# Selective state-space scan, layer norm, gated feed-forward and second norm

A Trainium2 kernel in raw Bass, and a series of changes to it. Each change is traced through the code, then its result is given.

The kernel runs a selective scan over four batch rows and, one round later, applies layer norm, a gated feed-forward and a second layer norm to the same row. In each of the 16 slots of a round that scans, GpSimd forms `dBx`, the scalar engine forms `dA`, the vector engine scans into `h`, the tensor engine transposes `h` into the two `H` banks, and the vector engine adds the result into `acc`. The feed-forward work for the previous row fills the gaps: gate and up products go to the four banks of `F`, Silu results and products pass through `sh`, and `hp` holds a high and a low fp16 part for the down product. `sh` also serves as `dt_next`, the time steps of the next row. Every order between engines comes from counting semaphores, of which `h_set` and `hl_set` start at 2 to stand for two free buffers.

## The inputs

The reference program's inputs, by name, type and shape:

~~~text
L0_attn_x: float32 [4, 512, 512]
L0_attn_A_log: float32 [512, 16]
L0_attn_D: float32 [512]
L0_attn_x_proj_w: float32 [48, 512]
L0_attn_dt_proj_w: float32 [512, 16]
L0_attn_dt_proj_b: float32 [512]
L0_ffn_gate_wq: int32 [1792, 512]
L0_ffn_gate_scale: float32 [1792]
L0_ffn_up_wq: int32 [1792, 512]
L0_ffn_up_scale: float32 [1792]
L0_ffn_down_wq: int32 [512, 1792]
L0_ffn_down_scale: float32 [512]
~~~

## The kernel

This version passes the check below.

~~~python
import concourse.bass as bass
from concourse import mybir
from contextlib import ExitStack
P = 128
BATCH, SEQ, D = 4, 512, 512
TC, KC = SEQ // P, D // P
NS, RK = 16, 16
XR = RK + 2 * NS
INTER = 1792
OT = INTER // P
SLOTS = NS
EPS = 1e-5
X_UP = 2048.0
W_MAX = 128.0
H_BOUND = (1.02 * D * W_MAX) ** 2
H_TOP = 60000.0
fp32, fp16, i32 = mybir.dt.float32, mybir.dt.float16, mybir.dt.int32
ALU = mybir.AluOpType
ACT = mybir.ActivationFunctionType
AXX = mybir.AxisListType.X
ds = bass.ds
def build(nc, x_d, xc_d, A_log, Dw, xproj, dtw, dt_b, wg, gs, wu, us, wd, dscale, identity, out):
    ctx = ExitStack()
    with ctx:
        def sb(name, shape, dt=fp32):
            return ctx.enter_context(nc.sbuf_tensor(name, shape, dt))
        def sem(name):
            return ctx.enter_context(nc.semaphore(name))
        ident = sb("ident", [P, P])
        A = sb("A", [P, KC, NS])
        D1 = sb("D1", [P, D])
        ds_bc = sb("ds_bc", [P, D])
        xw = sb("xw", [P, KC, XR])
        dtw_sb = sb("dtw_sb", [RK + 1, D])
        gs_sb = sb("gs_sb", [P, OT])
        us_sb = sb("us_sb", [P, OT])
        small = sb("small", [P, 5])
        gu = sb("gu", [P, OT])
        neg_half = sb("neg_half", [P, TC])
        wg16 = sb("wg16", [P, KC, INTER], fp16)
        wu16 = sb("wu16", [P, KC, INTER], fp16)
        wd16 = sb("wd16", [P, OT, D], fp16)
        x_tok = sb("x_tok", [P, TC, D])
        x_chan = sb("x_chan", [P, KC, SEQ])
        dt_chan = sb("dt_chan", [P, KC, SEQ])
        u_chan = sb("u_chan", [P, KC, SEQ])
        C_next = sb("C_next", [P, TC, NS])
        C_cur = sb("C_cur", [P, TC, NS])
        acc = sb("acc", [P, TC, D])
        x2 = sb("x2", [P, TC, D])
        ybuf = sb("ybuf", [P, TC, D])
        st = sb("st", [P, TC, 6])
        mv = sb("mv", [P, TC, 2])
        rstd = sb("rstd", [P, TC])
        st2 = sb("st2", [P, 6])
        mv2 = sb("mv2", [P, 2])
        ve2 = sb("ve2", [P, TC])
        nm2 = sb("nm2", [P, TC])
        rstd2 = sb("rstd2", [P, TC])
        nmr2 = sb("nmr2", [P, TC])
        Bb = sb("Bb", [P, 4, SEQ])
        dBx = sb("dBx", [P, 2, KC, SEQ])
        dA = sb("dA", [P, 2, KC, SEQ])
        h = sb("h", [P, 2, KC, SEQ])
        xh = sb("xh", [P, KC, SEQ], fp16)
        xl = sb("xl", [P, KC, SEQ], fp16)
        sh = sb("sh", [P, 4, SEQ])
        hp = sb("hp", [P, 2, OT, SEQ], fp16)
        stage = hp[:].rearrange("p a b c -> p (a b c)").bitcast(i32)
        dt_next = sh
        xh32 = xh[:].rearrange("p a b -> p (a b)").bitcast(fp32).rearrange("p (a b) -> p a b", a=2)
        xl32 = xl[:].rearrange("p a b -> p (a b)").bitcast(fp32).rearrange("p (a b) -> p a b", a=2)
        e_sp, t_sp = [xh32[:, 0, :], xl32[:, 0, :]], [xh32[:, 1, :], xl32[:, 1, :]]
        dtin = ybuf[0:RK + 1, 3, :]
        xp = ybuf[0:XR, 2, :]
        H = [ctx.enter_context(nc.psum_tensor(f"psH{i}", [P, D], fp32)) for i in range(2)]
        F = ctx.enter_context(nc.psum_tensor("psF", [P, 4, 512], fp32))
        G = [ctx.enter_context(nc.psum_tensor(f"psG{i}", [P, 512], fp32)) for i in range(2)]
        B_dram = nc.dram_tensor("B_rows", (2, NS, SEQ), fp32, kind="Internal").ap()
        def sems(*names):
            return [sem(n) for n in names]
        const_in, scale_in, x_in, xc_in, al_in, out_done, b_out = sems(
            "const_in", "scale_in", "x_in", "xc_in", "al_in", "out_done", "b_out")
        b_in = sems("b_in0", "b_in1", "b_in2", "b_in3")
        A_exp, A_set, D1_set, nh_set, zero_set = sems("A_exp", "A_set", "D1_set", "nh_set", "zero_set")
        c_gu, c_sq, c_max, c_par, c_all, c_pow, c_set, c_inv, scales_set = sems(
            "c_gu", "c_sq", "c_max", "c_par", "c_all", "c_pow", "c_set", "c_inv", "scales_set")
        went_on = sem("went_on")
        w_conv = sem("w_conv")
        dBx_ready, scan_done = sems("dBx_ready", "scan_done")
        dA_ready, H_done, acc_done = sems("dA_ready", "H_done", "acc_done")
        xp_ps, ones_set, xp_set, c_ps, cn_set, dt_cur, u_set, C_set, xd_set = sems(
            "xp_ps", "ones_set", "xp_set", "c_ps", "cn_set", "dt_cur", "u_set", "C_set", "xd_set")
        z_ps, z_abs, e_set, w1_set, r_set, ln_set, l_set, dt_set = sems(
            "z_ps", "z_abs", "e_set", "w1_set", "r_set", "ln_set", "l_set", "dt_set")
        ln1_st, ln1_mv, ln1_ve, ln1_rstd, x2_set, x2T_ps, xh_set, xl_set = sems(
            "ln1_st", "ln1_mv", "ln1_ve", "ln1_rstd", "x2_set", "x2T_ps", "xh_set", "xl_set")
        gate_ps, up_ps, silu_set, h_set, hh_set, hl_set = sems(
            "gate_ps", "up_ps", "silu_set", "h_set", "hh_set", "hl_set")
        down_ps, ds_done, y_set, ln2_st, ln2_mv, ln2_ve, ln2_rstd, ln2_nmr, out_set = sems(
            "down_ps", "ds_done", "y_set", "ln2_st", "ln2_mv", "ln2_ve", "ln2_rstd", "ln2_nmr", "out_set")
        block = ctx.enter_context(nc.Block())
        def wait(eng, s, value):
            if not isinstance(value, int) or value > 0:
                eng.wait_ge(s, value)
        def apart(eng):
            eng.sem_inc(went_on, 1)
        def w_chunks():
            for k in range(KC):
                yield wg[k * P:(k + 1) * P, :], wg16[:, k, :]
                yield wu[k * P:(k + 1) * P, :], wu16[:, k, :]
            for t0 in range(0, OT, 3):
                n = min(3, OT - t0)
                yield (wd.rearrange("(t p) d -> p t d", p=P)[:, t0:t0 + n, :],
                       wd16[:, t0:t0 + n, :])
        CH = list(w_chunks())
        CHW = INTER
        NST = OT * SEQ // CHW
        stage_in = [sem(f"stage_in{i}") for i in range(NST)]
        def place(i, dst):
            if len(dst.shape) == 2:
                return stage[:, (i % NST) * CHW:(i % NST) * CHW + INTER]
            n = dst.shape[1]
            return stage[:, (i % NST) * CHW:(i % NST) * CHW + n * D].rearrange("p (t d) -> p t d", d=D)
        DOWN_BY = (11, 13, 14, 15)
        DONE_BY = (13, 14, 15)
        def is_first(r):
            return isinstance(r, int) and r == 0
        @block.sync
        def _(sp):
            for k in range(KC):
                sp.dma_start(x_chan[:, k, :], xc_d[0, k * P:(k + 1) * P, :]).then_inc(xc_in, 16)
                if k == 0:
                    sp.dma_start(xw[:], xproj.rearrange("(k p) r -> p k r", p=P)).then_inc(const_in, 16)
            sp.dma_start(dtw_sb[0:RK, :], dtw).then_inc(const_in, 16)
            sp.dma_start(dtw_sb[RK:RK + 1, :], dt_b).then_inc(const_in, 16)
            sp.dma_start(ident[:], identity).then_inc(const_in, 16)
            sp.dma_start(A[:], A_log.rearrange("(k p) n -> p k n", p=P)).then_inc(al_in, 16)
            sp.dma_start(x_tok[:], x_d[0].rearrange("(c p) d -> p c d", p=P)).then_inc(x_in, 16)
            sp.dma_start(D1[:], Dw.to_broadcast([P, D])).then_inc(scale_in, 16)
            sp.dma_start(ds_bc[:], dscale.to_broadcast([P, D])).then_inc(scale_in, 16)
            sp.dma_start(gs_sb[:], gs).then_inc(scale_in, 16)
            sp.dma_start(us_sb[:], us).then_inc(scale_in, 16)
            def load_weights(i):
                if i < len(CH):
                    wait(sp, w_conv, i - NST + 1)
                    sp.dma_start(place(i, CH[i][1]), CH[i][0]).then_inc(stage_in[i % NST], 16)
            def rows_out(b, parity):
                sp.wait_ge(xp_set, b + 1)
                sp.dma_start(B_dram[parity], xp[RK + NS:XR, :]).then_inc(b_out, 16)
            def b_slot(r, s, parity, lane):
                wait(sp, dBx_ready, 16 * r + s - 3)
                sp.dma_start(Bb[:, lane, :], B_dram[parity, ds(s, 1), :].to_broadcast([P, SEQ])).then_inc(b_in[lane], 16)
            def four_slots(r, parity, first, weights=None):
                for n in range(4):
                    b_slot(r, first + n, parity, n)
                    if weights is not None:
                        load_weights(weights + n)
            rows_out(0, 0)
            sp.wait_ge(b_out, 16)
            for s in range(0, NS, 4):
                four_slots(0, 0, s, weights=s)
                if s == 8:
                    rows_out(1, 1)
            for r in range(1, BATCH):
                sp.wait_ge(b_out, 16 * (r + 1))
                with sp.Fori(0, 3) as i:
                    four_slots(r, r % 2, i * 4)
                if r + 1 < BATCH:
                    rows_out(r + 1, (r + 1) % 2)
                four_slots(r, r % 2, 12)
            sp.wait_ge(b_out, 16 * BATCH)
        @block.tensor
        def _(pe):
            def h_to_tok(r, s, par, c):
                if c == 0:
                    pe.wait_ge(scan_done, 16 * r + s)
                wait(pe, acc_done, 64 * r + 4 * s - 5 + c)
                for k in range(KC):
                    last = nc.tensor.transpose(H[c % 2][:, k * P:(k + 1) * P], h[:, 1 - par, k, c * P:(c + 1) * P], ident[:])
                last.then_inc(H_done, 1)
            def slot(r, s, par, work=(), before=True):
                for j in range(4):
                    if before:
                        h_to_tok(r, s, par, j)
                    if j < len(work):
                        work[j]()
            def product(w16, bank, t, done, x2_of=None):
                for k in range(KC):
                    if x2_of is not None:
                        pe.wait_ge(xh_set, 4 * (x2_of - 1) + k + 1)
                        pe.wait_ge(xl_set, 4 * (x2_of - 1) + k + 1)
                    for i, part in enumerate((xh, xl)):
                        last = nc.tensor.matmul(F[:, bank, :], w16[:, k, ds(t * P, P)], part[:, k, :],
                                                start=(k == 0 and i == 0), stop=(k == KC - 1 and i == 1))
                last.then_inc(done, 1)
            def gate(r, t, q, first=False):
                if not first:
                    pe.wait_ge(silu_set, OT * (r - 1) + t - 1)
                product(wg16, q, t, gate_ps, r if first and t == 0 else None)
            def up(r, t, q, first=False):
                if not first:
                    pe.wait_ge(h_set, OT * (r - 1) + t + 1)
                product(wu16, 2 + q, t, up_ps)
            def tiles(r, t):
                return [lambda: gate(r, t, 0), lambda: gate(r, t + 1, 1), lambda: up(r, t, 0), lambda: up(r, t + 1, 1)]
            def project_x(b):
                pe.wait_ge(xc_in, 64 * (b + 1))
                if is_first(b):
                    pe.wait_ge(const_in, 64)
                else:
                    pe.wait_ge(dt_set, 4 * b)
                for k in range(KC):
                    last = nc.tensor.matmul(G[0][0:XR, :], xw[:, k, :], x_chan[:, k, :], start=(k == 0), stop=(k == KC - 1))
                last.then_inc(xp_ps, 1)
            def c_to_tok(b):
                pe.wait_ge(xp_set, b + 1)
                apart(pe)
                for c in range(TC):
                    last = nc.tensor.transpose(G[1][:, c * 2 * NS:(c + 1) * 2 * NS], xp[0:2 * NS, c * P:(c + 1) * P],
                                               ident[0:2 * NS, 0:2 * NS])
                last.then_inc(c_ps, 1)
            def dt_raw(b, k):
                if k == 1:
                    pe.wait_ge(cn_set, b + 1)
                if k > 1:
                    pe.wait_ge(dt_set, 4 * b + k - 1)
                nc.tensor.matmul(G[k % 2][:], dtw_sb[:, k * P:(k + 1) * P], dtin, start=True, stop=True).then_inc(z_ps, 1)
            def x2_to_chan(r):
                pe.wait_ge(x2_set, 4 * r)
                for k in range(KC):
                    for c in range(TC):
                        last = nc.tensor.transpose(F[:, k, c * P:(c + 1) * P], x2[:, c, k * P:(k + 1) * P], ident[:])
                    last.then_inc(x2T_ps, 1)
            def down(r, first, after):
                for n in range(first, min(after, 4 * 2 * OT)):
                    c, i = n // (2 * OT), n % (2 * OT)
                    t, part = i % OT, i // OT
                    if n == 0:
                        pe.wait_ge(silu_set, OT * r)
                        pe.wait_ge(hh_set, OT * r - 2)
                    if n == OT - 2:
                        pe.wait_ge(hh_set, OT * r)
                    if n == OT:
                        pe.wait_ge(hl_set, OT * r + 2)
                    if n == 4 * OT:
                        pe.wait_ge(h_set, OT * r + 2)
                    last = nc.tensor.matmul(F[:, c, :], hp[:, part, t, c * P:(c + 1) * P], wd16[:, t, :],
                                            start=(i == 0), stop=(i == 27))
                    if i == 27:
                        last.then_inc(down_ps, 1)
            def round_(r, scans=True, ffn=True, setup=True):
                slot(r, 0, 0, before=ffn)
                if ffn:
                    if setup:
                        project_x(r + 1)
                    if scans:
                        h_to_tok(r, 1, 1, 0)
                        h_to_tok(r, 1, 1, 1)
                    if setup:
                        c_to_tok(r + 1)
                        dt_raw(r + 1, 0)
                    x2_to_chan(r)
                    pe.wait_ge(w_conv, len(CH))
                    gate(r, 0, 0, first=True)
                    if scans:
                        h_to_tok(r, 1, 1, 2)
                    gate(r, 1, 1, first=True)
                    if scans:
                        h_to_tok(r, 1, 1, 3)
                    up(r, 0, 0, first=True)
                    up(r, 1, 1, first=True)
                    if setup:
                        dt_raw(r + 1, 1)
                else:
                    slot(r, 1, 1)
                with pe.Fori(0, 2) as i:
                    work = tiles(r, 6 * i + 2) + tiles(r, 6 * i + 4) + tiles(r, 6 * i + 6) if ffn else []
                    for n in range(4):
                        slot(r, 4 * i + (2 + n), n % 2, work[3 * n:3 * n + 3], before=scans)
                if setup and not ffn:
                    project_x(r + 1)
                    c_to_tok(r + 1)
                    dt_raw(r + 1, 0)
                    dt_raw(r + 1, 1)
                for s in range(10, NS):
                    work = [lambda a=5 * (4 * (s - 10) + j): down(r, a, a + 5) for j in range(4)] if ffn else []
                    if setup and s in (12, 13):
                        dt_raw_2 = lambda k=s - 10: dt_raw(r + 1, k)
                        work = [lambda w=work: (w[0]() if w else None, dt_raw_2())] + work[1:]
                    slot(r, s, s % 2, work, before=scans)
            project_x(0)
            c_to_tok(0)
            for k in range(KC):
                dt_raw(0, k)
            round_(0, ffn=False)
            with pe.Fori(1, BATCH - 1) as r:
                round_(r)
            round_(BATCH - 1, setup=False)
            round_(BATCH, scans=False, setup=False)
        @block.scalar
        def _(act):
            def exps(r, s, par):
                wait(act, scan_done, 16 * r + s - 1)
                for j in range(KC):
                    nc.scalar.activation(dA[:, par, j, 1:SEQ], dt_chan[:, j, 1:SEQ], ACT.Exp,
                                         scale=A[:, j, ds(s, 1)]).then_inc(dA_ready, 1)
            def take_dt(r):
                act.wait_ge(dt_set, 4 * r + 4)
                wait(act, dA_ready, 64 * r)
                nc.scalar.copy(dt_chan[:], dt_next[:]).then_inc(dt_cur, 1)
                act.wait_ge(dt_cur, r + 1)
            def take_xp(b):
                if not is_first(b):
                    act.wait_ge(z_ps, 4 * b)
                    act.wait_ge(b_out, 16 * b)
                if not isinstance(b, int) or b > 2:
                    act.wait_ge(out_done, 64 * (b - 2))
                nc.scalar.activation(dtin, dtw_sb[:], ACT.Copy, bias=1.0, scale=0.0).then_inc(ones_set, 1)
                act.wait_ge(ones_set, b + 1)
                act.wait_ge(xp_ps, b + 1)
                nc.scalar.copy(dtin[0:RK, :], G[0][0:RK, :])
                nc.scalar.copy(xp, G[0][0:XR, :]).then_inc(xp_set, 1)
            def take_c(b):
                act.wait_ge(c_ps, b + 1)
                wait(act, C_set, b)
                nc.scalar.copy(C_next[:], G[1][:, 0:TC * 2 * NS].rearrange("p (c n) -> p c n", c=TC)[:, :, RK:RK + NS]
                               ).then_inc(cn_set, 1)
            def softplus_exp(b, k, r=0):
                n = 4 * b + k + 1
                act.wait_ge(z_ps, n)
                wait(act, dt_set, n - 2)
                if k == 0 and not is_first(r):
                    act.wait_ge(gate_ps, OT * r)
                    act.wait_ge(up_ps, OT * r)
                nc.scalar.activation(e_sp[k % 2], G[k % 2][:], ACT.Abs).then_inc(z_abs, 1)
                act.wait_ge(z_abs, n)
                nc.scalar.activation(e_sp[k % 2], e_sp[k % 2], ACT.Exp, scale=-1.0).then_inc(e_set, 1)
            def softplus_ln(b, k):
                act.wait_ge(r_set, 4 * b + k + 1)
                nc.scalar.activation(e_sp[k % 2], e_sp[k % 2], ACT.Ln, bias=1.0).then_inc(ln_set, 1)
            def high_x(r):
                for k in range(KC):
                    act.wait_ge(x2T_ps, 4 * (r - 1) + k + 1)
                    nc.scalar.activation(xh[:, k, :], F[:, k, :], ACT.Copy, scale=X_UP).then_inc(xh_set, 1)
            def silus(r, t):
                for q in range(2):
                    act.wait_ge(gate_ps, OT * (r - 1) + t + (q + 1))
                    act.wait_ge(h_set, OT * (r - 1) + t + (q + 1))
                    nc.scalar.activation(sh[:, q, :], F[:, q, :], ACT.Silu, scale=gs_sb[:, ds(t + q, 1)]).then_inc(silu_set, 1)
            def high_h(r, t):
                for q in range(2):
                    act.wait_ge(h_set, OT * (r - 1) + t + (q + 3))
                    nc.scalar.copy(hp[:, 0, ds(t + q, 1), :].rearrange("p a t -> p (a t)"), sh[:, 2 + q, :]).then_inc(hh_set, 1)
            def norm2(r, c):
                n = 4 * (r - 1) + c + 1
                act.wait_ge(ln2_nmr, n)
                nc.scalar.activation(ybuf[:, c, :], ybuf[:, c, :], ACT.Identity, bias=nmr2[:, c:c + 1],
                                     scale=rstd2[:, c:c + 1]).then_inc(out_set, 1)
                act.wait_ge(out_set, n)
                act.dma_start(out[ds((r - 1) * SEQ + c * P, P), :], ybuf[:, c, :]).then_inc(out_done, 16)
            def load_chan(r):
                act.wait_ge(u_set, r + 1)
                for k in range(KC):
                    act.dma_start(x_chan[:, k, :],
                                  xc_d[ds(r + 1, 1), k * P:(k + 1) * P, :].rearrange("a p t -> p (a t)")).then_inc(xc_in, 16)
            def load_tok(r):
                act.wait_ge(acc_done, 64 * r + 4)
                act.dma_start(x_tok[:], x_d[ds(r + 1, 1), :, :].rearrange("a (c p) d -> p (a c) d", p=P)).then_inc(x_in, 16)
            def convert(i):
                if 0 <= i < len(CH):
                    act.wait_ge(stage_in[i % NST], 16 * (i // NST + 1))
                    nc.scalar.copy(CH[i][1], place(i, CH[i][1])).then_inc(w_conv, 1)
            def late_slot(r, s, setup=True):
                if setup and s >= 11 and s <= 14:
                    softplus_ln(r + 1, s - 11)
                if setup and s <= 13:
                    softplus_exp(r + 1, s - 10, r)
            def round_(r, scans=True, ffn=True, setup=True, last3=True):
                if scans:
                    take_dt(r)
                    exps(r, 0, 0)
                    if setup:
                        load_chan(r)
                    exps(r, 1, 1)
                if last3:
                    norm2(r - 1, 3)
                if setup:
                    take_xp(r + 1)
                if ffn:
                    high_x(r)
                if scans:
                    exps(r, 2, 0)
                if setup:
                    take_c(r + 1)
                if ffn and scans:
                    act.wait_ge(u_set, r + 1)
                    apart(act)
                with act.Fori(0, 2) as i:
                    for n in range(4):
                        if ffn and n < 3:
                            silus(r, 6 * i + 2 * n)
                        if scans:
                            exps(r, 4 * i + (3 + n), (1 + n) % 2)
                        if ffn and n < 3:
                            high_h(r, 6 * i + 2 * n)
                if ffn:
                    silus(r, 12)
                    high_h(r, 12)
                if setup:
                    load_tok(r)
                late_slot(r, 10, setup)
                for s in range(11, NS):
                    if scans:
                        exps(r, s, s % 2)
                    late_slot(r, s, setup)
                    if ffn and s in DONE_BY:
                        norm2(r, DONE_BY.index(s))
            def round_0():
                take_dt(0)
                for s in range(NS):
                    exps(0, s, s % 2)
                    convert(s - 1)
                    if s == 2:
                        load_chan(0)
                        load_tok(0)
                    if s == 10:
                        take_xp(1)
                        take_c(1)
                    if s >= 10:
                        late_slot(0, s)
            act.wait_ge(const_in, 64)
            take_xp(0)
            take_c(0)
            for k in range(KC):
                softplus_exp(0, k)
                softplus_ln(0, k)
            act.wait_ge(al_in, 16)
            nc.scalar.activation(A[:], A[:], ACT.Exp).then_inc(A_exp, 1)
            act.wait_ge(A_set, 1)
            act.wait_ge(zero_set, 1)
            round_0()
            act.wait_ge(scales_set, 1)
            round_(1, last3=False)
            with act.Fori(2, BATCH - 1) as r:
                round_(r)
            round_(BATCH - 1, setup=False)
            round_(BATCH, scans=False, setup=False)
            norm2(BATCH, 3)
            act.wait_ge(out_done, 64 * BATCH)
        @block.gpsimd
        def _(pool):
            def b_slot(r, s, par, lane, fourth):
                pool.wait_ge(b_in[lane], 64 * r + 16 * fourth + 16)
                wait(pool, scan_done, 16 * r + s - 1)
                nc.gpsimd.tensor_tensor(dBx[:, par, :, :], u_chan[:],
                                        Bb[:, lane:lane + 1, :].to_broadcast([P, KC, SEQ]), ALU.mult).then_inc(dBx_ready, 1)
            def static_slot(r, s):
                b_slot(r, s, s % 2, s % 4, s // 4)
            def take_row(r):
                pool.wait_ge(dt_set, 4 * r + 4)
                wait(pool, dBx_ready, 16 * r)
                nc.gpsimd.tensor_tensor(u_chan[:], dt_next[:], x_chan[:], ALU.mult).then_inc(u_set, 1)
                pool.wait_ge(u_set, r + 1)
            def rstd1(r):
                pool.wait_ge(ln1_ve, r)
                nc.gpsimd.tensor_tensor(rstd[:], mv[:, :, 1], neg_half[:], ALU.pow).then_inc(ln1_rstd, 1)
            def rstd_2(r, c):
                pool.wait_ge(ln2_ve, 4 * (r - 1) + c + 1)
                nc.gpsimd.tensor_tensor(rstd2[:, c:c + 1], ve2[:, c:c + 1], neg_half[:, 0:1], ALU.pow).then_inc(ln2_rstd, 1)
                pool.wait_ge(ln2_rstd, 4 * (r - 1) + c + 1)
                nc.gpsimd.tensor_tensor(nmr2[:, c:c + 1], nm2[:, c:c + 1], rstd2[:, c:c + 1], ALU.mult).then_inc(ln2_nmr, 1)
            def low_h(r, t):
                for q in range(2):
                    pool.wait_ge(hh_set, OT * (r - 1) + t + (q + 1))
                    nc.gpsimd.tensor_tensor(hp[:, 1, ds(t + q, 1), :].rearrange("p a t -> p (a t)"), sh[:, 2 + q, :],
                                            hp[:, 0, ds(t + q, 1), :].rearrange("p a t -> p (a t)"),
                                            ALU.subtract).then_inc(hl_set, 1)
            def scale_x(r):
                pool.wait_ge(x_in, 16 * r + 16)
                nc.gpsimd.tensor_tensor(x_tok[:], x_tok[:], D1[:].rearrange("p (a d) -> p a d", a=1).to_broadcast([P, TC, D]),
                                        ALU.mult).then_inc(xd_set, 1)
            def round_(r, scans=True, ffn=True, last3=True, setup=True):
                if scans:
                    take_row(r)
                    static_slot(r, 0)
                    static_slot(r, 1)
                if last3:
                    rstd_2(r - 1, 3)
                if ffn:
                    rstd1(r)
                if scans:
                    static_slot(r, 2)
                with pool.Fori(0, 2) as i:
                    for n in range(4):
                        if scans:
                            b_slot(r, 4 * i + (3 + n), (1 + n) % 2, (3 + n) % 4, i + (3 + n) // 4)
                        if ffn and n < 3:
                            low_h(r, 6 * i + 2 * n)
                if ffn:
                    low_h(r, 12)
                for s in range(11, NS):
                    if scans:
                        static_slot(r, s)
                    if setup and s == 12:
                        scale_x(r + 1)
                    if ffn and s in DONE_BY:
                        rstd_2(r, DONE_BY.index(s))
            nc.gpsimd.memset(dA[:], 0.0).then_inc(zero_set, 1)
            nc.gpsimd.memset(neg_half[:], -0.5).then_inc(nh_set, 1)
            pool.sem_inc(hl_set, 2)
            pool.wait_ge(nh_set, 1)
            round_(0, ffn=False, last3=False)
            pool.wait_ge(c_par, 1)
            nc.gpsimd.partition_all_reduce(small[:, 1:2], small[:, 0:1], P, bass.bass_isa.ReduceOp.max).then_inc(c_all, 1)
            pool.wait_ge(c_all, 1)
            nc.gpsimd.tensor_tensor(small[:, 2:3], small[:, 1:2], neg_half[:, 0:1], ALU.pow).then_inc(c_pow, 1)
            round_(1, last3=False)
            with pool.Fori(2, BATCH - 1) as r:
                round_(r)
            round_(BATCH - 1, setup=False)
            round_(BATCH, scans=False, setup=False)
            rstd_2(BATCH, 3)
        @block.vector
        def _(dve):
            def scan(r, s, par):
                dve.wait_ge(dBx_ready, 16 * r + s + 1)
                dve.wait_ge(dA_ready, 64 * r + 4 * s + 4)
                wait(dve, H_done, 64 * r + 4 * s - 4)
                nc.vector.tensor_tensor_scan(h[:, par, :, :].rearrange("p k t -> p (k t)"),
                                             dA[:, par, :, :].rearrange("p k t -> p (k t)"),
                                             dBx[:, par, :, :].rearrange("p k t -> p (k t)"), 0.0,
                                             ALU.mult, ALU.add).then_inc(scan_done, 1)
            def add(r, s, c, n):
                dve.wait_ge(H_done, 64 * r + 4 * s - 3 + c)
                wait(dve, acc_done, 64 * r + 4 * s - 7 + c)
                before = x_tok if isinstance(n, int) and n == 0 else acc
                nc.vector.scalar_tensor_tensor(acc[:, c, :], H[c % 2][:], C_cur[:, c, ds(n, 1)], before[:, c, :],
                                               ALU.mult, ALU.add).then_inc(acc_done, 1)
            def slot(r, s, par, scans=True, between=()):
                if scans:
                    scan(r, s, par)
                for c in range(TC):
                    if c < len(between) and between[c] is not None:
                        between[c]()
                    if scans:
                        add(r, s, c, s - 1)
                if len(between) > TC:
                    between[TC]()
            def ln1_stats(r, c):
                dve.wait_ge(acc_done, 64 * r - 3 + c)
                apart(dve)
                nc.vector.bn_stats(st[:, c, :], acc[:, c, :]).then_inc(ln1_st, 1)
            def ln1_var(r):
                dve.wait_ge(ln1_st, 4 * r)
                apart(dve)
                for c in range(TC):
                    last = nc.vector.bn_aggr(mv[:, c, :], st[:, c, :])
                last.then_inc(ln1_mv, 1)
                dve.wait_ge(ln1_mv, r)
                nc.vector.tensor_scalar(mv[:, :, 1], mv[:, :, 1], EPS, None, ALU.add).then_inc(ln1_ve, 1)
            def ln1(r):
                dve.wait_ge(ln1_rstd, r)
                if not isinstance(r, int) or r > 1:
                    dve.wait_ge(y_set, 4 * r - 4)
                for c in range(TC):
                    nc.vector.tensor_scalar(x2[:, c, :], acc[:, c, :], mv[:, c, 0:1], rstd[:, c:c + 1],
                                            ALU.subtract, ALU.mult).then_inc(x2_set, 1)
            def take_C(r):
                dve.wait_ge(cn_set, r + 1)
                nc.vector.tensor_copy(C_cur[:], C_next[:]).then_inc(C_set, 1)
                dve.wait_ge(C_set, r + 1)
                dve.wait_ge(xd_set, r + 1)
            def softplus_lost(b, k):
                n = 4 * b + k + 1
                dve.wait_ge(e_set, n)
                nc.vector.tensor_scalar(t_sp[k % 2], e_sp[k % 2], 1.0, -1.0, ALU.add, ALU.add).then_inc(w1_set, 1)
                dve.wait_ge(w1_set, n)
                nc.vector.tensor_tensor(t_sp[k % 2], e_sp[k % 2], t_sp[k % 2], ALU.subtract).then_inc(r_set, 1)
            def softplus_sum(b, k):
                n = 4 * b + k + 1
                dve.wait_ge(ln_set, n)
                nc.vector.tensor_tensor(t_sp[k % 2], t_sp[k % 2], e_sp[k % 2], ALU.add).then_inc(l_set, 1)
                dve.wait_ge(l_set, n)
                nc.vector.scalar_tensor_tensor(dt_next[:, k, :], G[k % 2][:], 0.0, t_sp[k % 2], ALU.max, ALU.add
                                               ).then_inc(dt_set, 1)
            def low_x(r):
                for k in range(KC):
                    dve.wait_ge(xh_set, 4 * (r - 1) + k + 1)
                    nc.vector.scalar_tensor_tensor(xl[:, k, :], F[:, k, :], X_UP, xh[:, k, :],
                                                   ALU.mult, ALU.subtract).then_inc(xl_set, 1)
            def tiles(r, t, qs=range(2)):
                for q in qs:
                    dve.wait_ge(up_ps, OT * (r - 1) + t + (q + 1))
                    dve.wait_ge(silu_set, OT * (r - 1) + t + (q + 1))
                    dve.wait_ge(hl_set, OT * (r - 1) + t + (q + 1))
                    nc.vector.scalar_tensor_tensor(sh[:, 2 + q, :], F[:, 2 + q, :], us_sb[:, ds(t + q, 1)], sh[:, q, :],
                                                   ALU.mult, ALU.mult).then_inc(h_set, 1)
            def finish(r, c, setup):
                n = 4 * (r - 1) + c + 1
                dve.wait_ge(down_ps, n)
                if not isinstance(r, int):
                    dve.wait_ge(out_done, 64 * r - 64)
                elif r > 1:
                    dve.wait_ge(out_done, 64 * (r - 1))
                if setup and c == 2:
                    dve.wait_ge(b_out, 16 * r + 32)
                    dve.wait_ge(cn_set, r + 2)
                if setup and c == 3:
                    dve.wait_ge(z_ps, 4 * r + 8)
                nc.vector.tensor_tensor(ybuf[:, c, :], F[:, c, :], ds_bc[:], ALU.mult).then_inc(ds_done, 1)
                dve.wait_ge(ds_done, n)
                nc.vector.tensor_tensor(ybuf[:, c, :], ybuf[:, c, :], x2[:, c, :], ALU.add).then_inc(y_set, 1)
                dve.wait_ge(y_set, n)
                apart(dve)
                nc.vector.bn_stats(st2[:], ybuf[:, c, :]).then_inc(ln2_st, 1)
                dve.wait_ge(ln2_st, n)
                apart(dve)
                nc.vector.bn_aggr(mv2[:], st2[:]).then_inc(ln2_mv, 1)
                dve.wait_ge(ln2_mv, n)
                nc.vector.tensor_scalar(nm2[:, c:c + 1], mv2[:, 0:1], -1.0, None, ALU.mult)
                nc.vector.tensor_scalar(ve2[:, c:c + 1], mv2[:, 1:2], EPS, None, ALU.add).then_inc(ln2_ve, 1)
                dve.wait_ge(ln2_ve, n)
            def round_(r, scans=True, ffn=True, setup=True):
                if scans:
                    scan(r, 0, 0)
                if ffn:
                    for c in range(TC):
                        add(r, 0, c, NS - 1)
                        if c > 0:
                            ln1_stats(r, c - 1)
                    ln1_stats(r, TC - 1)
                    ln1_var(r)
                if ffn:
                    ln1(r)
                    dve.wait_ge(x2_set, 4 * r)
                if scans:
                    take_C(r)
                    add(r, 1, 0, 0)
                    add(r, 1, 1, 0)
                if ffn:
                    low_x(r)
                if scans:
                    scan(r, 1, 1)
                    add(r, 1, 2, 0)
                    add(r, 1, 3, 0)
                if ffn:
                    if scans:
                        dve.wait_ge(u_set, r + 1)
                        dve.wait_ge(dt_cur, r + 1)
                        apart(dve)
                with dve.Fori(0, 2) as i:
                    for n in range(4):
                        halves = [lambda q=q, n=n: tiles(r, 6 * i + 2 * n, qs=(q,)) for q in range(2)] if ffn and n < 3 else []
                        slot(r, 4 * i + (2 + n), n % 2, scans, [None] * min(n, 2) + halves)
                for s in range(10, NS):
                    between = [None] * 5
                    if ffn and s == 10:
                        between = [lambda: tiles(r, 12, qs=(0,)), lambda: tiles(r, 12, qs=(1,)), None, None, None]
                    if setup and s <= 13:
                        between[3] = lambda k=s - 10: softplus_lost(r + 1, k)
                    if setup and 11 <= s <= 14:
                        between[1] = lambda k=s - 11: softplus_sum(r + 1, k)
                    if ffn and s in DOWN_BY:
                        between[4] = lambda c=DOWN_BY.index(s): finish(r, c, setup)
                    between = between if between[4] else between[:4]
                    slot(r, s, s % 2, scans, between)
            dve.sem_inc(h_set, 2)
            for k in range(KC):
                softplus_lost(0, k)
                softplus_sum(0, k)
            dve.wait_ge(A_exp, 1)
            nc.vector.tensor_scalar(A[:], A[:], -1.0, None, ALU.mult).then_inc(A_set, 1)
            dve.wait_ge(scale_in, 64)
            nc.vector.tensor_scalar(D1[:], D1[:], 1.0, None, ALU.add).then_inc(D1_set, 1)
            dve.wait_ge(D1_set, 1)
            dve.wait_ge(x_in, 16)
            nc.vector.tensor_tensor(x_tok[:], x_tok[:], D1[:].rearrange("p (a d) -> p a d", a=1).to_broadcast([P, TC, D]),
                                    ALU.mult).then_inc(xd_set, 1)
            nc.vector.tensor_tensor(gu[:], gs_sb[:], us_sb[:], ALU.mult).then_inc(c_gu, 1)
            dve.wait_ge(c_gu, 1)
            nc.vector.tensor_tensor(gu[:], gu[:], gu[:], ALU.mult).then_inc(c_sq, 1)
            dve.wait_ge(c_sq, 1)
            nc.vector.reduce_max(small[:, 0:1], gu[:], AXX).then_inc(c_max, 1)
            dve.wait_ge(c_max, 1)
            nc.vector.tensor_scalar(small[:, 0:1], small[:, 0:1], 1e-30, None, ALU.max).then_inc(c_par, 1)
            round_(0, ffn=False)
            dve.wait_ge(c_pow, 1)
            nc.vector.tensor_scalar(small[:, 3:4], small[:, 2:3], H_TOP / H_BOUND, None, ALU.mult).then_inc(c_set, 1)
            dve.wait_ge(c_set, 1)
            nc.vector.reciprocal(small[:, 4:5], small[:, 3:4]).then_inc(c_inv, 1)
            dve.wait_ge(c_inv, 1)
            nc.vector.tensor_scalar(ds_bc[:], ds_bc[:], small[:, 4:5], None, ALU.mult)
            nc.vector.tensor_scalar(us_sb[:], us_sb[:], small[:, 3:4], 1.0 / X_UP, ALU.mult, ALU.mult)
            nc.vector.tensor_scalar(gs_sb[:], gs_sb[:], 1.0 / X_UP, None, ALU.mult).then_inc(scales_set, 1)
            dve.wait_ge(scales_set, 1)
            with dve.Fori(1, BATCH - 1) as r:
                round_(r)
            round_(BATCH - 1, setup=False)
            round_(BATCH, scans=False, setup=False)
def kernel(**inputs):
    import numpy as np
    import concourse.bacc as bacc
    from concourse.bass_utils import run_bass_kernel_spmd
    a = {k.replace("L0_attn_", "").replace("L0_ffn_", ""): np.asarray(val) for k, val in inputs.items()}
    def t_(w):
        return np.ascontiguousarray(w.T)
    arrays = {
        "x": np.ascontiguousarray(a["x"]),
        "x_chan": np.ascontiguousarray(a["x"].transpose(0, 2, 1)),
        "A_log": np.ascontiguousarray(a["A_log"]),
        "Dw": a["D"].reshape(1, -1),
        "xproj": t_(np.concatenate([a["x_proj_w"][:RK], a["x_proj_w"][RK + NS:], a["x_proj_w"][RK:RK + NS]])),
        "dtw": t_(a["dt_proj_w"]),
        "dt_b": a["dt_proj_b"].reshape(1, -1),
        "wg": t_(a["gate_wq"]),
        "gs": t_(a["gate_scale"].reshape(-1, 128)),
        "wu": t_(a["up_wq"]),
        "us": t_(a["up_scale"].reshape(-1, 128)),
        "wd": t_(a["down_wq"]),
        "dscale": a["down_scale"].reshape(1, -1),
        "identity": np.eye(128, dtype=np.float32),
    }
    nc = bacc.Bacc("TRN2", target_bir_lowering=False, num_devices=1)
    args = [nc.dram_tensor(f"in_{n}", v.shape, mybir.dt.from_np(v.dtype), kind="ExternalInput").ap()
            for n, v in arrays.items()]
    out = nc.dram_tensor("out_y", (BATCH * SEQ, D), fp32, kind="ExternalOutput").ap()
    build(nc, *args, out)
    r = run_bass_kernel_spmd(nc, [{f"in_{n}": v for n, v in arrays.items()}], core_ids=[0])
    return r.results[0]["out_y"].reshape(BATCH, SEQ, D)
~~~

## The check

Each version is built for the chip and then run in the instruction-level simulator with its race detector on. The run must end, and the outputs must be finite and agree with the reference within bounds. A version can fail by a data race (a PSUM bank conflict among them), a semaphore race, a deadlock, NaN or inf, wrong values, a read of memory that it has not written, or a refusal by the build. The simulator fills memory that was never written with NaN and refuses most reads of bytes that still belong to an earlier tile.

## Change 1, to the kernel above

~~~diff
--- before.py
+++ after.py
@@ -343,12 +343,11 @@
                 for k in range(KC):
                     act.wait_ge(x2T_ps, 4 * (r - 1) + k + 1)
                     nc.scalar.activation(xh[:, k, :], F[:, k, :], ACT.Copy, scale=X_UP).then_inc(xh_set, 1)
-            def silus(r, t):
+            def tiles(r, t):
                 for q in range(2):
                     act.wait_ge(gate_ps, OT * (r - 1) + t + (q + 1))
                     act.wait_ge(h_set, OT * (r - 1) + t + (q + 1))
                     nc.scalar.activation(sh[:, q, :], F[:, q, :], ACT.Silu, scale=gs_sb[:, ds(t + q, 1)]).then_inc(silu_set, 1)
-            def high_h(r, t):
                 for q in range(2):
                     act.wait_ge(h_set, OT * (r - 1) + t + (q + 3))
                     nc.scalar.copy(hp[:, 0, ds(t + q, 1), :].rearrange("p a t -> p (a t)"), sh[:, 2 + q, :]).then_inc(hh_set, 1)
@@ -398,15 +397,12 @@
                     apart(act)
                 with act.Fori(0, 2) as i:
                     for n in range(4):
-                        if ffn and n < 3:
-                            silus(r, 6 * i + 2 * n)
                         if scans:
                             exps(r, 4 * i + (3 + n), (1 + n) % 2)
                         if ffn and n < 3:
-                            high_h(r, 6 * i + 2 * n)
-                if ffn:
-                    silus(r, 12)
-                    high_h(r, 12)
+                            tiles(r, 6 * i + 2 * n)
+                if ffn:
+                    tiles(r, 12)
                 if setup:
                     load_tok(r)
                 late_slot(r, 10, setup)
@@ -491,14 +487,14 @@
                     rstd1(r)
                 if scans:
                     static_slot(r, 2)
+                if ffn:
+                    low_h(r, 0)
                 with pool.Fori(0, 2) as i:
                     for n in range(4):
                         if scans:
                             b_slot(r, 4 * i + (3 + n), (1 + n) % 2, (3 + n) % 4, i + (3 + n) // 4)
-                        if ffn and n < 3:
+                        if ffn and n > 0:
                             low_h(r, 6 * i + 2 * n)
-                if ffn:
-                    low_h(r, 12)
                 for s in range(11, NS):
                     if scans:
                         static_slot(r, s)
@@ -541,12 +537,10 @@
                 if scans:
                     scan(r, s, par)
                 for c in range(TC):
+                    if scans:
+                        add(r, s, c, s - 1)
                     if c < len(between) and between[c] is not None:
                         between[c]()
-                    if scans:
-                        add(r, s, c, s - 1)
-                if len(between) > TC:
-                    between[TC]()
             def ln1_stats(r, c):
                 dve.wait_ge(acc_done, 64 * r - 3 + c)
                 apart(dve)
@@ -648,22 +642,20 @@
                     if scans:
                         dve.wait_ge(u_set, r + 1)
                         dve.wait_ge(dt_cur, r + 1)
-                        apart(dve)
                 with dve.Fori(0, 2) as i:
                     for n in range(4):
                         halves = [lambda q=q, n=n: tiles(r, 6 * i + 2 * n, qs=(q,)) for q in range(2)] if ffn and n < 3 else []
-                        slot(r, 4 * i + (2 + n), n % 2, scans, [None] * min(n, 2) + halves)
+                        slot(r, 4 * i + (2 + n), n % 2, scans, [None] + halves)
                 for s in range(10, NS):
-                    between = [None] * 5
+                    between = [None] * 4
                     if ffn and s == 10:
-                        between = [lambda: tiles(r, 12, qs=(0,)), lambda: tiles(r, 12, qs=(1,)), None, None, None]
+                        between = [lambda: tiles(r, 12, qs=(0,)), lambda: tiles(r, 12, qs=(1,)), None, None]
                     if setup and s <= 13:
-                        between[3] = lambda k=s - 10: softplus_lost(r + 1, k)
+                        between[3 if s == 10 else 1] = lambda k=s - 10: softplus_lost(r + 1, k)
                     if setup and 11 <= s <= 14:
-                        between[1] = lambda k=s - 11: softplus_sum(r + 1, k)
+                        between[0] = lambda k=s - 11: softplus_sum(r + 1, k)
                     if ffn and s in DOWN_BY:
-                        between[4] = lambda c=DOWN_BY.index(s): finish(r, c, setup)
-                    between = between if between[4] else between[:4]
+                        between[3] = lambda c=DOWN_BY.index(s): finish(r, c, setup)
                     slot(r, s, s % 2, scans, between)
             dve.sem_inc(h_set, 2)
             for k in range(KC):
~~~

The change merges the scalar `silus` and `high_h` into one `tiles` after `exps`, moves `low_h(r, 0)` and `low_h(r, 6)` one `b_slot` earlier, runs each vector `add` before its `between` entry, moves the softplus and `finish` entries, and drops one `apart(dve)`. Two things are to be checked: whether the waits on `h_set`, `hh_set` and `hl_set` can all be met in the new order, and whether `sh` is overwritten only after `dt_next` is read.

`h_set` and `hl_set` each start at 2. In round 1, vector slot 2 needs `static_slot(r, 2)` and `exps(r, 2, 0)`, which both stand ahead of the reordered lines. Tiles 0 and 1 wait for `hl_set` 1 and 2, the two Silu calls for `h_set` 1 and 2: the seeds meet all four. The tiles raise `h_set` to 4, the scalar copies waiting for 3 and 4 raise `hh_set` to 2, and `low_h(r, 0)` raises `hl_set` to 4, as tiles 2 and 3 require. The `b_slot` behind it serves slot 3, which comes later on the vector queue.

`low_h(r, 6)` and `low_h(r, 12)` follow `b_slot` 6 and 10, whose slots compute those tiles. In slot 10 tile 13 (entry 1) precedes `softplus_lost` (entry 3), so the scalar copy waiting for 16 is released before `e_set` is awaited.

`dt_next` is `sh`. `take_row` reads it and raises `u_set`; `take_dt` copies it and raises `dt_cur`. In rounds 1 to 3 the scalar and vector engines both await the two at `r + 1` before their loops. The dropped line only incremented `went_on`, which nothing awaits.

Verdict: it passes the check.

Result: the version passed the check.

## Change 2, on top of change 1

~~~diff
--- before.py
+++ after.py
@@ -625,11 +625,13 @@
                             ln1_stats(r, c - 1)
                     ln1_stats(r, TC - 1)
                     ln1_var(r)
+                if scans:
+                    scan(r, 1, 1)
+                    take_C(r)
                 if ffn:
                     ln1(r)
                     dve.wait_ge(x2_set, 4 * r)
                 if scans:
-                    take_C(r)
                     add(r, 1, 0, 0)
                     add(r, 1, 1, 0)
                 if ffn:
@@ -642,6 +644,7 @@
                     if scans:
                         dve.wait_ge(u_set, r + 1)
                         dve.wait_ge(dt_cur, r + 1)
+                        apart(dve)
                 with dve.Fori(0, 2) as i:
                     for n in range(4):
                         halves = [lambda q=q, n=n: tiles(r, 6 * i + 2 * n, qs=(q,)) for q in range(2)] if ffn and n < 3 else []
~~~

The change adds `scan(r, 1, 1)` and moves `take_C(r)` ahead of `ln1(r)` in the vector `round_`, and adds `apart(dve)` before its loop. Two things are to be checked: whether `C_cur` is overwritten only after the adds of slot 0 have read it, and whether `scan_done` rises by the counts that `h_to_tok`, `exps` and `b_slot` assume when they reuse or read `h`, `dA` and `dBx`.

`C_cur` is read only by `add`, on the vector engine. `ln1_stats(r, TC - 1)` waits for `acc_done` at 64r, the count of slot 0's last `add`, and `take_C(r)` still comes after it; round 0 has no slot 0 adds. The overwrite is in order.

The diff adds `scan(r, 1, 1)` but leaves the one after `low_x(r)`, so slot 1 is scanned twice and `scan_done` rises twice. In round 0 it is 1 after slot 0 and 2 after the first `scan(0, 1, 1)`. GpSimd's `b_slot` for slot 3 waits for 3 - 1 = 2 and then rewrites `dBx[:, 1]`. The vector engine goes through `take_C` and two adds and reads `dBx[:, 1]` again; its wait, `dBx_ready` at 2, covers slots 0 and 1 only. The slot 3 write and this second read are unordered.

Against this second scan the other buffers are held in round 0: `exps(0, 3, 1)` follows the `acc_done` 4 wait in `load_tok(0)`, and `h_to_tok` of slot 2 waits for `acc_done` 3, both raised behind the second scan. `dBx` breaks first.

Verdict: it fails with a data race.

Result: the version failed with a data race.

~~~text
RaceCondition: Single-core race (core 0)
READ(dBx) without proper synchronization with prior op WRITE(dBx) which is Pool instruction #12, but this READ is only synchronized with Pool instructions through #10.
Prior Instruction I-4432 :  PL TensorTensor wait:S[scan_done]>=R[Pool_tmp_4429] out=[dt.float32@dBx_set+2048:[[4096, 128], [1, 2048]]] in=[dt.float32@u_chan_set:[[2048, 128], [1, 2048]], dt.float32@Bb_set+1536:[[2048, 128], [0, 4], [1, 512]]] op=AluOpType.mult  update:S[dBx_ready]++1
[cut]
~~~

## Change 3, on top of change 1

~~~diff
--- before.py
+++ after.py
@@ -185,12 +185,11 @@
                         h_to_tok(r, s, par, j)
                     if j < len(work):
                         work[j]()
-            def product(w16, bank, t, done, x2_of=None):
+            def product(w16, bank, t, done, first=None):
                 for k in range(KC):
-                    if x2_of is not None:
-                        pe.wait_ge(xh_set, 4 * (x2_of - 1) + k + 1)
-                        pe.wait_ge(xl_set, 4 * (x2_of - 1) + k + 1)
                     for i, part in enumerate((xh, xl)):
+                        if first is not None:
+                            pe.wait_ge((xh_set, xl_set)[i], 4 * (first - 1) + k + 1)
                         last = nc.tensor.matmul(F[:, bank, :], w16[:, k, ds(t * P, P)], part[:, k, :],
                                                 start=(k == 0 and i == 0), stop=(k == KC - 1 and i == 1))
                 last.then_inc(done, 1)
@@ -394,7 +393,6 @@
                     take_c(r + 1)
                 if ffn and scans:
                     act.wait_ge(u_set, r + 1)
-                    apart(act)
                 with act.Fori(0, 2) as i:
                     for n in range(4):
                         if scans:
@@ -505,6 +503,7 @@
             nc.gpsimd.memset(dA[:], 0.0).then_inc(zero_set, 1)
             nc.gpsimd.memset(neg_half[:], -0.5).then_inc(nh_set, 1)
             pool.sem_inc(hl_set, 2)
+            pool.sem_inc(h_set, 2)
             pool.wait_ge(nh_set, 1)
             round_(0, ffn=False, last3=False)
             pool.wait_ge(c_par, 1)
@@ -649,15 +648,14 @@
                 for s in range(10, NS):
                     between = [None] * 4
                     if ffn and s == 10:
-                        between = [lambda: tiles(r, 12, qs=(0,)), lambda: tiles(r, 12, qs=(1,)), None, None]
+                        between = [lambda: tiles(r, 12, qs=(0,)), None, lambda: tiles(r, 12, qs=(1,)), None]
                     if setup and s <= 13:
-                        between[3 if s == 10 else 1] = lambda k=s - 10: softplus_lost(r + 1, k)
+                        between[1] = lambda k=s - 10: softplus_lost(r + 1, k)
                     if setup and 11 <= s <= 14:
                         between[0] = lambda k=s - 11: softplus_sum(r + 1, k)
                     if ffn and s in DOWN_BY:
                         between[3] = lambda c=DOWN_BY.index(s): finish(r, c, setup)
                     slot(r, s, s % 2, scans, between)
-            dve.sem_inc(h_set, 2)
             for k in range(KC):
                 softplus_lost(0, k)
                 softplus_sum(0, k)
~~~

The change makes `product` wait separately for `xh_set` and `xl_set`, removes `apart(act)`, moves the `h_set` seed to GpSimd, and reorders slot 10's `between` entries. Two things are to be checked: whether the seed of `h_set` reaches every waiter with the same count as before, and whether the `e_set` that `softplus_lost` awaits in slot 10 can be raised before the vector engine runs `tiles(r, 12, qs=(1,))`.

`pool.sem_inc(h_set, 2)` takes the place of `dve.sem_inc(h_set, 2)`, so `h_set` still starts at 2 and each waiter finds the same counts.

Slot 10 now runs `softplus_lost(r + 1, 0)` before tile 13. In round 1 that call awaits `e_set` 9, which the scalar engine raises in `late_slot`, behind `tiles(r, 12)`. The last copy there waits for `h_set` 2 + 14 = 16, and without tile 13 the count is 15. Vector waits for scalar and scalar for vector: a closed circle, but in slot 10.

The same round breaks before its inner loop. `gate(r, 0, 0, first=True)` calls `product`, whose first matmul now waits only for `xh_set` 1 and overwrites `F[:, 0, :]`. `low_x` k = 0 is released by that same count and reads `F[:, 0, :]` to form `xl`. Its completion raises `xl_set`, awaited only before the second matmul. The write and the read are unordered; the Trainium skill's page "PSUM — Partial Sum Buffer" says two engines on one bank and quadrant at once collide, and `low_x` may also read gate sums.

Verdict: it fails with a data race.

Result: the version failed with a data race.

~~~text
PsumBankConflict: PSUM bank conflict (core 0): PE WRITE(psF) and the earlier DVE READ(psF) both use PSUM bank 2, partitions 0-31, and nothing orders them: the earlier instruction is DVE instruction #143 and engine PE is only synchronized with DVE instructions through #139. Two engines may not access one 2048-byte PSUM bank within the same 32-partition quadrant at the same time, reads included and whether or not their bytes overlap (here partitions 0-127 on DVE and 0-127 on PE): the bank is one single-ported RAM per partition and the hardware does not arbitrate. On trn2 the NEFF runs to completion and NRT reports TRAINIUM_NC_ERROR_TYPE_PSUM_COLLISION (NRT_EXEC_COMPLETED_WITH_ERR, code 1004), a colliding read can return corrupted data and a colliding Activation or DVE write is mostly dropped; measured for every pairing of a PE write, an Activation read or write and a DVE read or write in one block, clean across quadrants and across banks. Order the two with a semaphore wait, or put them on different banks. (neuron-cc's scheduler fences such pairs, in a pass concourse does not run; Tile serializes the accesses to each PSUM bank.)
[cut]
~~~
